# A change to a kernel

A Trainium2 kernel in raw Bass. Each change is traced through the code before it is run; then its result is given, and at the end why.

## The inputs

From the reference program:

~~~python
kernel_name = 'mk_decoder_preln_d1_seqx_r2_47ac77'
~~~

The reference program's inputs, by name, type and shape:

~~~text
x: float32 [16, 224, 512]
ctx_1024: float32 [16, 750, 512]
mask_1x1xSxS2_fk1: float32 [1, 1, 224, 750]
L0_attn_norm_w: float32 [512]
L0_attn_W_in: float32 [512, 2048]
L0_attn_conv_w: float32 [1024, 4]
L0_attn_conv_b: float32 [1024]
L0_attn_W_x: float32 [1024, 96]
L0_attn_W_dt: float32 [64, 1024]
L0_attn_b_dt: float32 [1024]
L0_attn_A_log: float32 [1024, 16]
L0_attn_D: float32 [1024]
L0_attn_W_out: float32 [1024, 512]
L0_xattn_Wq: float32 [512, 512]
L0_xattn_bq: float32 [512]
L0_xattn_Wk: float32 [512, 512]
L0_xattn_bk: float32 [512]
L0_xattn_Wv: float32 [512, 512]
L0_xattn_bv: float32 [512]
L0_xattn_Wo: float32 [512, 512]
L0_xattn_bo: float32 [512]
L0_ffn_w1: float32 [2048, 512]
L0_ffn_b1: float32 [2048]
L0_ffn_w2: float32 [512, 2048]
L0_ffn_b2: float32 [512]
~~~

## The kernel

This version passes the check below. Parts that the changes do not touch are left out, as marked.

~~~python
from contextlib import ExitStack
import numpy as np
import concourse.bass as bass
from concourse import mybir
P = 128
F32 = mybir.dt.float32
F32R = mybir.dt.float32r
ALU = mybir.AluOpType
ACT = mybir.ActivationFunctionType
AX_X = mybir.AxisListType.X
BANK = 512
EPS = 1e-5
NEG_INF_SCALE = -1e9
LOG1P_SMALL = 2.0 ** -8
class Memory:
    def __init__(self, nc, stack, prefix):
        self.nc, self.stack, self.prefix = nc, stack, prefix
    def sbuf(self, name, shape, dtype=F32):
# ... lines 19 to 22 left out
    def inside(self, name, shape, start, dtype=F32):
        return self.nc.alloc_sbuf_tensor_at(self.prefix + name, shape, dtype, offset=start)
    def psum(self, name, shape):
        return self.stack.enter_context(self.nc.psum_tensor(self.prefix + name, shape, F32))
# ... lines 27 to 35 left out
        self.engine, self.sem, self.count = engine, sem, 0
# ... lines 37 to 44 left out
        row = 4 * F
# ... lines 46 to 54 left out
class Early:
    def __init__(self, mem, L, D, DI, R, N, KEYS, F, KC=125):
        TT, KD, M, FT = L // 2, D // P, DI // P, F // P
# ... lines 58 to 74 left out
        row = 4 * D
        assert 4 * KEYS * KD >= 5 * row and KEYS // KC >= 6 and place["wo"] + KD * row >= place["hT"] + 8 * row
        for name, shape, at, dtype in (
            ("x_0", [P, 4, D], place["keys0"], F32), ("x_1", [P, 4, D], place["hT"], F32),
            ("x_2", [P, 4, D], place["hT"] + 4 * row, F32), ("rows", [P, 4, D], place["v0"], F32),
            ("rowsT_hi", [P, KD, 4 * P], place["wq"], F32R), ("rowsT_lo", [P, KD, 4 * P], place["xt0"], F32R),
            *((f"{name}_w2_{i}", [P, D], at, dtype) for name, dtype in (("raw", F32), ("sign", F32R))
              for i, at in enumerate((place["keys0"] + 4 * row, place["v0"] + 4 * row, place["v0"] + 5 * row))),
# ... lines 83 to 87 left out
    engine = steps.engine
# ... lines 89 to 95 left out
def mamba_phase(nc, t, x1_dram, bc_dram, du_dram, k_dram, v_dram, wsum, ident, shared, early):
    B, L, D = t["x"].shape
    TT = L // 2
    KD = D // P
    DI = t["W_out"].shape[0]
    M = DI // P
# ... lines 102 to 110 left out
    PAIRS = M // 2
    SLOTS = G4 * M
    ROW = L + 1
    CHUNK = Q * ROW
    BANKS = 3
    ZS = 3
    XS = 4
    AHEAD = 5
    WINS = len(shared.w_in)
    KC = 125
# ... lines 121 to 131 left out
    with ExitStack() as stack:
        mem = Memory(nc, stack, "a_")
# ... lines 134 to 137 left out
        w_x, w_dt, h, hT, conv, du = (early[name] for name in ("w_x", "w_dt", "h", "scan_hT", "conv", "du"))
# ... lines 139 to 146 left out
        xt = [*(early[f"scan_xt{i}"] for i in range(XS - 1)), mem.sbuf("xt3", [TT, 2, D])]
# ... lines 148 to 167 left out
        S = mem.semaphores(
            "weights", "w_out_in", "w_in0", "w_in1", "w_kv_in", "ctx0", "ctx1",
            "kv_ps", "kv", "kv_out0", "kv_out1",
            "xin0", "xin1", "xin2", "xin3", "xout0", "xout1", "xout2", "xout3", "piece", "bc_stored",
            "bc0", "bc1", "du_out", "rep0", "rep1", "rep2",
            "a_exp", "const", "log_small", "squares", "guess", "gain", "h", "res", "hT_ps", "hT", "x_ps", "z_ps",
# ... lines 174 to 220 left out
        for n, slot in enumerate(kv_slot):
# ... lines 222 to 225 left out
        bank_of = {}
# ... lines 227 to 234 left out
        def rows(buffer):
# ... lines 236 to 238 left out
        def tensor_program():
            freed = [None] * BANKS
            turn = [0]
            def take_bank(unit, sem, value):
                bank = bank_of[unit] = turn[0] % BANKS
                turn[0] += 1
                if freed[bank] is not None:
                    pe.wait_ge(*freed[bank])
                freed[bank] = (S[sem], value)
                return bank
# ... lines 249 to 268 left out
            def project(b, name, pair):
                pe.wait_ge(S["hT"], 2 * (b + 1))
                unit = in_unit(b, name, pair)
# ... lines 272 to 294 left out
            def out_proj(b, i):
                bank = take_bank(("o", b, i), "sum", 2 * b + i + 1)
                pe.wait_ge(S["gated"], b + 1)
                if b == 0:
                    pe.wait_ge(S["w_out_in"], 16)
                for m in range(M):
                    if b == B - 1 and m == LAST:
                        pe.wait_ge(S["gated"], B + 1)
                    mm = pe.matmul(work[0:TT, bank, :], yT[b % 2][:, m, i * TT:(i + 1) * TT], w_out[:, m, :],
                                   start=(m == 0), stop=(m == M - 1))
                mm.then_inc(S["o_ps"], 1)
# ... lines 306 to 352 left out
        def scalar_program():
# ... lines 354 to 371 left out
            def normalise(b):
# ... lines 373 to 375 left out
                for i in range(2):
                    act.activation(h[:, i, :], xt[b % XS][:, i, :], ACT.Identity, scale=rsqrt[:, 1, i:i + 1],
                                   bias=gain[:, 0, i:i + 1]).then_inc(S["h"], 1)
            def scale_residual(b):
                act.wait_ge(S["h"], 2 * (b + 1))
                for i in range(2):
                    e = act.activation(xt[b % XS][:, i, :], xt[b % XS][:, i, :], ACT.Identity, scale=gain[:, 1, i:i + 1],
                                       bias=gain[:, 2, i:i + 1])
# ... lines 384 to 445 left out
            def softplus_parts(b, pair):
# ... lines 447 to 456 left out
                act.activation(view, conv[:, cols, :], ACT.Square, scale=3.0 ** -0.5,
                               bias=series_bias[:]).then_inc(S["square"], 1)
# ... lines 459 to 480 left out
            def load_next(i):
                dst, src, sem = (
# ... lines 483 to 552 left out
        def vector_program():
# ... lines 554 to 564 left out
            def older_taps(b, pair):
                bank = bank_of["x", b, pair]
                dve.wait_ge(S["tap"], PAIRS * b + pair + 1)
# ... lines 568 to 578 left out
            def softplus_series(b, pair):
                cols = slice(2 * pair, 2 * pair + 2)
                series = pair_of_tiles("dt", b, pair)
                dve.wait_ge(S["square"], PAIRS * b + pair + 1)
# ... lines 583 to 585 left out
                dve.scalar_tensor_tensor(
                    out=dt[:, cols, :], in0=series, scalar=LOG1P_SMALL * (LOG1P_SMALL ** 2 / 3 - LOG1P_SMALL / 2 + 1),
                    in1=dt[:, cols, :], op0=ALU.min, op1=ALU.add).then_inc(S["part"], 1)
            def scan_states(g):
# ... lines 590 to 594 left out
                dve.tensor_tensor_scan(state if g % G4 else whole, state, whole, 0.0, ALU.mult,
                                       ALU.add).then_inc(S["scan"], 1)
# ... lines 597 to 603 left out
            def add_y(turn_of):
# ... lines 605 to 608 left out
                dve.tensor_tensor(dst, dst, yps[:, 0:2 * L].rearrange("p (j l) -> p j l", j=2),
                                  ALU.add).then_inc(S["y"], 1)
            def add_residual(b, i):
                bank = bank_of["o", b, i]
                dve.wait_ge(S["o_ps"], 2 * b + i + 1)
                dve.wait_ge(S["res"], b + 1)
                dve.tensor_tensor(xt[b % XS][:, i, :], xt[b % XS][:, i, :], work[0:TT, bank, :],
                                  ALU.add).then_inc(S["sum"], 1)
# ... lines 617 to 626 left out
                dve.tensor_scalar(early["bq"][:], early["bq"][:], SCALE, None, ALU.mult)
# ... lines 628 to 636 left out
            for i in range(DA):
                dve.memset(rows(states[:, i, :])[:, :, 0:1], 0.0).then_inc(S["const"], 1)
# ... lines 639 to 666 left out
        def gpsimd_program():
            steps = Steps(pool, S["pool_step"])
            def squares_of(b):
# ... lines 670 to 674 left out
                pool.tensor_scalar(squares[:, 1, :], mv[:, :, 1], 1.0 + EPS, EPS * EPS, ALU.mult,
                                   ALU.add).then_inc(S["squares"], 1)
# ... lines 677 to 701 left out
            def softplus_sum(b):
                pool.wait_ge(S["part"], PAIRS * (b + 1))
                pool.wait_ge(S["log_part"], PAIRS * (b + 1))
                pool.tensor_tensor(dt, dt, conv[:], ALU.add).then_inc(S["dt"], 1)
# ... lines 706 to 710 left out
            def gate(b):
                pool.wait_ge(S["y"], PAIRS * (b + 1))
                pool.wait_ge(S["zs"], 2 * (b + 1))
                pool.tensor_tensor(yT[b % 2][:], yT[b % 2][:], zs[b % ZS][:], ALU.mult).then_inc(S["gated"], 1)
            def gate_last(tiles, pairs):
                b = B - 1
                pool.wait_ge(S["y"], PAIRS * b + pairs)
# ... lines 718 to 720 left out
            def rsqrt_of_next():
                pool.wait_ge(S["next_stats"], 1)
                pool.tensor_scalar(early["var_eps"][:], early["mv"][:, :, 1], EPS, None, ALU.add).then_inc(S["next_var"], 1)
# ... lines 724 to 748 left out
        def sync_program():
            def load_x(b):
                if b >= XS:
                    sp.wait_ge(S[f"xout{b % XS}"], 16 * (b // XS))
                sp.dma_start(xt[b % XS][:], t["x"][b].rearrange("(i p) d -> p i d", p=TT)).then_inc(S[f"xin{b % XS}"], 16)
# ... lines 754 to 781 left out
            def store_x1(b):
                sp.wait_ge(S["sum"], 2 * (b + 1))
                sp.dma_start(x1_dram[b].rearrange("(i p) d -> p i d", p=TT), xt[b % XS][:]).then_inc(S[f"xout{b % XS}"], 16)
# ... lines 785 to 788 left out
            def load_w_in(b, name, pair):
                unit = in_unit(b, name, pair)
# ... lines 791 to 794 left out
                sp.dma_start(w_in[unit % WINS][:],
                             t["W_in"].rearrange("(k p) m -> p k m", p=P)[:, :, first:first + 2 * P]
                             ).then_inc(S[f"w_in{unit % WINS}"], 16)
# ... lines 798 to 804 left out
            def store_kv(n):
# ... lines 806 to 812 left out
                else:
                    sp.dma_start(v_dram[b, first + half * KC:first + (half + 1) * KC, :],
                                 out[0:KC, :]).then_inc(S[f"kv_out{n % OUTS}"], 16)
# ... lines 816 to 857 left out
def attention_phase(nc, t, x1_dram, x2_dram, k_dram, v_dram, mv_dram, mv2, row_mv, wsum, ident, shared, early, sps):
    B, D, KEYS = t["ctxT"].shape
    L = x1_dram.shape[1]
    TT = L // 2
    KD = D // P
    HEADS = 16
    DH = D // HEADS
    GROUP = P // DH
    GROUPS = HEADS // GROUP
    SLOTS = HEADS
    KC = 125
    CHUNKS = KEYS // KC
    HALF = KEYS // 2
# ... lines 871 to 876 stand in the diff
        mem = Memory(nc, stack, "b_")
        wq, wo, bq, mask, ln, hT = (early[name] for name in ("wq", "wo", "bq", "mask", "ln", "hT"))
        bv = mem.sbuf("bv", [P, KD])
        bv_wide = mem.sbuf("bv_wide", [P, KD, TT])
        bo = mem.sbuf("bo", [P, D])
        stats1, mv1, var_eps, guess, tmp, rstd = (early[n] for n in ("stats", "mv", "var_eps", "guess", "tmp", "rstd"))
        keys = [early["keys0"], mem.sbuf("keys1", [P, GROUPS, KEYS])]
        q32 = [mem.sbuf(f"q32_{i}", [P, L]) for i in range(2)]
        v = [early["v0"], mem.sbuf("v1", [KC, CHUNKS, D])]
        xt = [early["xt0"], mem.sbuf("xt1", [TT, 2, D])]
# ... lines 887 to 893 left out
        rwide = mem.sbuf("rwide", [TT, 2, GROUP, DH])
        pT = [mem.sbuf(f"pT{i}", [KC, 2, GROUP * CHUNKS, TT]) for i in range(2)]
        rb = mem.sbuf("rb", [P, L])
        oT = [mem.sbuf(f"oT{i}", [P, GROUPS, L]) for i in range(2)]
        x2_var, x2_guess, x2_tmp = (mem.sbuf(name, [TT, 2]) for name in ("x2_var", "x2_guess", "x2_tmp"))
        alpha2 = mem.sbuf("alpha2", [P, KD])
        diag = mem.sbuf("diag", [P, KD, P])
        ones = mem.sbuf("ones", [P, P])
# ... lines 902 to 904 left out
        alpha1, alpha2_row, b1, b2 = (early[name] for name in ("alpha1", "alpha2_row", "b1", "b2"))
        rows_in, rows, rowsT = early["x_0"], early["rows"], (early["rowsT_hi"], early["rowsT_lo"])
        F = t["w1"].shape[0]
        FT = F // P
        T = 4 * P
        LAST = (B - 1) * SLOTS
        ROWS_AT = (LAST + 13, LAST + 14, LAST + 17, LAST + 18)
# ... lines 912 to 919 stand in the diff
            "ln", "res", "unit", "hT", "q32", "v0", "v1", "bv", "bo",
            "s_ps", "ttr", "nmax", "exp", "t_ps", "pt_act", "pt_dve",
            "rwide", "rb", "pv", "oT", "x2", "x2_read", "stats", "stats_out", "dve_step", "pool_step",
            "x2_var", "x2_log", "x2_guess", "x2_rstd", "biases", "const", "alpha2", "alpha2_row", "s1", "mv_in0", "mv_in1",
            "rows_in", "w2_in", "w2", "rows", "rows_hi", "rows_lo", "f_ps")
        slots = range(-6, B * SLOTS + SLOTS // 2 + 4)
        unit_of, bank_of = {}, {}
        def buffer_of(block):
            return block % 3 if block < THREE else (block - THREE) % 2
        def used_by(block):
# ... lines 930 to 947 stand in the diff
                freed[bank] = (S[sem], value)
                return bank
            def signal(unit, instruction):
                unit_of[unit] = unit_of.get("last", 0) + 1
                unit_of["last"] = unit_of[unit]
                instruction.then_inc(S["unit"], 1)
            def transpose_h(b, part):
                bank = take_bank(("hT", b, part), "hT", 2 * (b - 1) + part + 1)
# ... lines 956 to 969 stand in the diff
                G = b * GROUPS + g
                bank = take_bank(("q", G, 0), "q32", G + 1)
# ... lines 972 to 978 stand in the diff
                G, i, half = n // GROUP, n // 2 % 2, n % 2
                b, g = G // GROUPS, G % GROUPS
                if b:
                    pe.wait_ge(S[f"k{b % 2}"], 16 * loads(b))
                pe.wait_ge(S["q32"], G + 1)
                if n:
                    pe.wait_ge(S["ttr"], GROUP * n)
                for j in range(GROUP):
                    rows = slice(j * DH, (j + 1) * DH)
                    mm = pe.matmul(sps[0:TT, j, 0:HALF], q32[G % 2][rows, i * TT:(i + 1) * TT],
                                   keys[b % 2][rows, g, half * HALF:(half + 1) * HALF], start=True, stop=True)
                mm.then_inc(S["s_ps"], 1)
# ... lines 991 to 1005 stand in the diff
            def spread_sums(G):
# ... lines 1007 to 1049 stand in the diff
                pe.wait_ge(S["rows_lo"], KD)
                pe.wait_ge(S["ttr"], GROUP * N_ALL)
                for k in range(KD):
                    for part in range(2):
                        mm = pe.matmul(sps[:, f, 0:T], shared.s1[:, k, f * P:(f + 1) * P], rowsT[part][:, k, :],
                                       start=(k == 0 and part == 0), stop=(k == KD - 1 and part == 1))
                mm.then_inc(S["f_ps"], 1)
            for slot in slots:
                before = 3 <= slot <= N_ALL + 2
# ... lines 1059 to 1062 left out
                if 0 <= slot < N_ALL:
                    scores(slot)
                if before:
                    for pair in range(PAIRS):
                        transpose_p(slot - 3, pair)
                for b in range(B):
                    at = slot - b * SLOTS
                    if at in Q_AT:
                        project_q(b, Q_AT.index(at))
# ... lines 1072 to 1079 stand in the diff
                        if 7 <= at - part < 7 + SLOTS and (at - part - 7) % 4 == 0:
                            weigh_v(b, (at - part - 7) // 4, part)
                    if 8 <= at < 8 + SLOTS and (at - 8) % 4 == 0:
# ... lines 1083 to 1087 left out
            pe.wait_ge(S["f_ps"], 3)
        def scalar_program():
            def keep_hT(b, part):
# ... lines 1091 to 1097 stand in the diff
                act.activation(guess[:], var_eps[:], ACT.Ln).then_inc(S["row_log"], 1)
                act.wait_ge(S["row_log"], b)
                act.activation(guess[:], guess[:], ACT.Exp, scale=-0.5).then_inc(S["row_guess"], 1)
            def keep_q(G):
                g = G % GROUPS
# ... lines 1103 to 1109 stand in the diff
                G = block // 2
                head = G % GROUPS * GROUP + j
                act.wait_ge(S["nmax"], block + 1)
                if G >= GROUPS:
                    act.wait_ge(S["rwide"], G - GROUPS + 1)
                scores = sc[buffer_of(block)][:, j, :]
                act.activation(scores, scores, ACT.Exp, scale=-1.0, bias=nmax[:, block % 3, j:j + 1],
                               accum_out=esum[:, block % 2, head:head + 1]).then_inc(S["exp"], 1)
            def keep_pT(m, pair):
                tile = m * PAIRS + pair
                act.wait_ge(S["t_ps"], tile + 1)
                if m >= 2 * GROUP:
                    act.wait_ge(S["pv"], m // GROUP - 1)
                act.activation(place(m, pair), transposed(tile), ACT.Copy).then_inc(S["pt_act"], 1)
            def keep_sums(G):
# ... lines 1125 to 1131 stand in the diff
            def sign_w2(i):
                act.wait_ge(S["w2_in"], 16 * 4)
                act.activation(s2[i][:], raw_w2[i][:], ACT.Sign).then_inc(S["w2"], 1)
            def guess_rsqrt_x2(b):
                act.wait_ge(S["x2_var"], b + 1)
                act.activation(x2_guess[:], x2_var[:], ACT.Ln).then_inc(S["x2_log"], 1)
                act.wait_ge(S["x2_log"], b + 1)
                act.activation(x2_guess[:], x2_guess[:], ACT.Exp, scale=-0.5).then_inc(S["x2_guess"], 1)
# ... lines 1140 to 1146 stand in the diff
                    sign_w1(2 + slot - 3 * SLOTS, 1)
                if slot - LAST - 14 in range(2):
                    sign_w1(slot - LAST - 14, 2)
                if slot - LAST - 10 in range(4):
                    sign_w2(slot - LAST - 10)
                ready = 2 <= slot <= N_ALL + 1
# ... lines 1153 to 1163 left out
                if before:
# ... lines 1165 to 1178 left out
        def vector_program(steps):
            def stats_of_x1(b):
                dve.wait_ge(S[f"xin{b % 2}"], 16 * loads(b))
                for i in range(2):
                    steps.after(dve.bn_stats(stats1[:, i, :], xt[b % 2][:, i, :]))
# ... lines 1184 to 1190 left out
            def normalise(b):
                dve.wait_ge(S["stats1"], b)
                dve.wait_ge(S["rstd"], b)
                if b >= 2:
                    dve.wait_ge(S["unit"], unit_of["hT", b - 1, 1])
                for i in range(2):
                    e = dve.tensor_scalar(ln[:, i, :], xt[b % 2][:, i, :], mv1[:, i, 0:1], rstd[:, i:i + 1],
                                          ALU.subtract, ALU.mult)
                e.then_inc(S["ln"], 1)
            def widen_bv():
                dve.wait_ge(S["bv_in"], 16)
                dve.tensor_copy(bv_wide[:], bv[:].unsqueeze(2).broadcast_to([P, KD, TT])).then_inc(S["bv"], 1)
# ... lines 1203 to 1209 stand in the diff
                dve.wait_ge(S["s_ps"], n + 1)
                if half == 0 and block:
                    dve.wait_ge(S["nmax"], block)
                if half == 0 and block >= 3:
                    dve.wait_ge(S["t_ps"], 2 * PAIRS * (used_by(block) + 1))
                for j in range(GROUP):
                    dve.tensor_tensor_reduce(
                        out=sc[buffer_of(block)][:, j, cols], in0=sps[0:TT, j, 0:HALF], in1=mask[:, block % 2, cols],
                        scale=-1.0, scalar=3.0e38, op0=ALU.add, op1=ALU.min,
# ... lines 1219 to 1223 left out
            def keep_pT(m):
                tile = m * PAIRS + 1
                dve.wait_ge(S["t_ps"], tile + 1)
                if m >= 2 * GROUP:
                    dve.wait_ge(S["pv"], m // GROUP - 1)
                dve.tensor_copy(place(m, 1), transposed(tile)).then_inc(S["pt_dve"], 1)
            def invert_sums(b, g):
                G = b * GROUPS + g
                dve.wait_ge(S["exp"], 2 * GROUP * (G + 1))
                if G:
                    dve.wait_ge(S["unit"], unit_of["r", G - 1, 0])
                steps.after(dve.reciprocal(rsum[:], esum[:, :, g * GROUP:(g + 1) * GROUP]))
                steps.settle()
                for i in range(2):
                    e = dve.tensor_copy(rwide[:, i], rsum[:, i, :].unsqueeze(2).broadcast_to([TT, GROUP, DH]))
                e.then_inc(S["rwide"], 1)
            def scale_o(b, g):
                G = b * GROUPS + g
                dve.wait_ge(S["pv"], G + 1)
# ... lines 1243 to 1254 stand in the diff
                if b:
                    dve.wait_ge(S["stats"], b)
                for i in range(2):
                    e = dve.bn_stats(stats[:, i, :], xt[b % 2][:, i, :])
# ... lines 1259 to 1263 left out
            def scales():
                dve.tensor_scalar(alpha1[:], wsum[:, 0:FT], 1.0 / D, None, ALU.mult)
                dve.tensor_reduce(alpha2[:], wsum[:, FT:].rearrange("p (r c) -> p r c", c=F // D), AX_X,
                                  ALU.add).then_inc(S["alpha2"], 1)
                dve.wait_ge(S["alpha2"], 1)
                for k in range(KD):
                    dve.tensor_scalar(diag[:, k, :], ident[:], alpha2[:, k:k + 1], 1.0 / F, ALU.mult,
                                      ALU.mult).then_inc(S["const"], 1)
# ... lines 1272 to 1278 stand in the diff
                dve.wait_ge(S["pv"], GROUPS * (B - 1))
                for i in range(4):
                    e = dve.tensor_scalar(rows[:, i, :], rows_in[:, i, :], row_mv[:, i, 0:1], row_mv[:, i, 1:2],
                                          ALU.subtract, ALU.mult)
                e.then_inc(S["rows"], 1)
            def split_rows(k):
# ... lines 1285 to 1291 stand in the diff
                if slot == 2:
# ... lines 1293 to 1301 stand in the diff
                    if 9 <= at < 9 + SLOTS and (at - 9) % 4 == 0:
                        scale_o(b, (at - 9) // 4)
                if 0 <= slot < N_ALL:
# ... lines 1305 to 1314 left out
                        row_stats(b)
                if before:
# ... lines 1317 to 1324 stand in the diff
                    split_rows(ROWS_AT.index(slot))
        def gpsimd_program():
            steps = Steps(pool, S["pool_step"])
            def rsqrt_of_rows(b):
# ... lines 1329 to 1331 left out
                pool.tensor_scalar(var_eps[:], mv1[:, :, 1], EPS, None, ALU.add).then_inc(S["row_var"], 1)
# ... lines 1333 to 1337 left out
            def rsqrt_of_x2(b):
# ... lines 1339 to 1341 left out
                pool.tensor_scalar(x2_var[:], mv2[:, 2 * b:2 * b + 2, 1], EPS, None, ALU.add).then_inc(S["x2_var"], 1)
# ... lines 1343 to 1345 left out
            def add_bo(b):
                if b:
                    pool.wait_ge(S["ln"], b)
                else:
                    pool.wait_ge(S["bo"], 1)
# ... lines 1351 to 1362 left out
        def sync_program():
            def load_x1(b):
# ... lines 1365 to 1367 left out
                sp.dma_start(xt[b % 2][:], x1_dram[b].rearrange("(i p) d -> p i d", p=TT)).then_inc(S[f"xin{b % 2}"], 16)
# ... lines 1369 to 1372 left out
            def store_x2(b):
                sp.wait_ge(S["x2"], 2 * (b + 1))
                sp.dma_start(x2_dram[b].rearrange("(i p) d -> p i d", p=TT), xt[b % 2][:]).then_inc(S[f"xout{b % 2}"], 16)
# ... lines 1376 to 1379 left out
            def load_v(b):
                if b >= 2:
                    sp.wait_ge(S["pv"], GROUPS * (b - 1))
                sp.dma_start(v[b % 2][:], v_dram[b].rearrange("(c p) d -> p c d", p=KC)).then_inc(S[f"v{b % 2}"], 16)
            def load_w1(half):
                if half == 0:
                    sp.wait_ge(S["t_ps"], 2 * PAIRS * THREE)
# ... lines 1387 to 1389 left out
            def load_mv(first, last, sem):
                sp.wait_ge(S["stats_out"], 16 * -(-last * P // L))
                sp.dma_start(row_mv[:, first:last, :],
                             mv_dram.rearrange("b l c -> (b l) c").rearrange("(n p) c -> p n c", p=P)[:, first:last, :]
                             ).then_inc(S[sem], 16)
# ... lines 1395 to 1398 left out
            def load_w2():
                sp.wait_ge(S["pv"], GROUPS * (B - 1))
# ... lines 1401 to 1429 left out
        act.dma_start(bv[:], t["bv"]).then_inc(S["bv_in"], 16)
        act.dma_start(bo[:], t["bo"].partition_broadcast(P)).then_inc(S["bo_in"], 16)
# ... lines 1432 to 1440 left out
def ffn_phase(nc, t, x2_dram, mv_dram, out, row_mv, ident, shared, early, first_s2, stored, sps):
    B, L, D = x2_dram.shape
    TILES = 4
    T = TILES * P
    STEPS = B * L // T
    KD = D // P
# ... lines 1447 to 1451 left out
    with ExitStack() as stack:
        mem = Memory(nc, stack, "c_")
        s1 = shared.s1
        QUARTER = F // D
        b1, b2, alpha1, alpha2_row = (early[name] for name in ("b1", "b2", "alpha1", "alpha2_row"))
# ... lines 1457 to 1460 left out
        xt = [early[f"x_{i}"] for i in range(3)]
        ln = early["rows"]
        hT = [[early["rowsT_hi"], early["rowsT_lo"]], [mem.sbuf(f"hT1_{n}", [P, KD, T], F32R) for n in ("hi", "lo")]]
# ... lines 1464 to 1466 left out
        fps, tps = sps[:, 0:3, :], sps[:, 3, :]
        ops = mem.psum("ops", [P, TILES, BANK])
        S = mem.semaphores(
            *(f"w2_{a}" for a in range(1, KD)), "xin0", "xin1", "xin2", "xout0", "xout1", "xout2", "mv_in", "sign", "ln", "res", "h_ps", "h_hi", "h_lo", "f_ps", "gelu", "g_hi", "g_lo", "o_ps", "o_tile", "prod", "sum", "sum_dve")
# ... lines 1471 to 1538 left out
        def scalar_program():
# ... lines 1540 to 1542 left out
            def keep_h(c, k):
# ... lines 1544 to 1549 left out
                act.activation(hT[c % 2][0][:, k, :], tps[:, 0:T], ACT.Copy).then_inc(S["h_hi"], 1)
            def gelu(n):
# ... lines 1552 to 1556 left out
                act.activation(g32[n % 2][:], fps[:, n % 3, 0:T], ACT.Gelu, scale=alpha1[:, f:f + 1],
                               bias=b1[:, f:f + 1]).then_inc(S["gelu"], 1)
# ... lines 1559 to 1567 left out
        def vector_program():
# ... lines 1569 to 1579 left out
            def split_h(c, k):
                hi, lo = hT[c % 2]
                dve.wait_ge(S["h_hi"], (c - 1) * KD + k + 1)
                dve.tensor_tensor(lo[:, k, :], tps[:, 0:T], hi[:, k, :].bitcast(F32), ALU.subtract).then_inc(S["h_lo"], 1)
# ... lines 1584 to 1588 left out
            def scale_out(c):
                for i in range(TILES):
# ... lines 1591 to 1594 left out
                    dve.tensor_tensor(prod[i][:], ops[:, i, :], alpha2_row[:], ALU.mult).then_inc(S["prod"], 1)
                    if c == STEPS - 1 and i % 2:
                        dve.wait_ge(S["prod"], m + 1)
                        dve.wait_ge(S["res"], c + 1)
                        dve.tensor_tensor(xt[c % 3][:, i, :], xt[c % 3][:, i, :], prod[i][:],
                                          ALU.add).then_inc(S["sum_dve"], 1)
# ... lines 1601 to 1611 left out
        def gpsimd_program():
# ... lines 1613 to 1622 left out
            def add_out(c):
                pool.wait_ge(S["res"], c + 1)
                for i in range(0, TILES, 2 if c == STEPS - 1 else 1):
                    m = c * TILES + i
                    pool.wait_ge(S["prod"], m + 1)
                    pool.tensor_tensor(xt[c % 3][:, i, :], xt[c % 3][:, i, :], prod[i][:],
                                       ALU.add).then_inc(S["sum"], 1)
# ... lines 1630 to 1681 left out
def decoder_layer(nc, t, out):
    B, L, D = t["x"].shape
    TT = L // 2
# ... lines 1685 to 1693 left out
    with ExitStack() as stack:
        mem = Memory(nc, stack, "")
        ident = mem.sbuf("ident", [P, P])
# ... lines 1697 to 1702 left out
        sps = mem.psum("sps", [P, 4, BANK])
# ... lines 1704 to 1706 left out
def kernel(**inputs):
# ... lines 1708 to 1721 left out
    arrays = {"x": i["x"], "ctxT": i["ctx_1024"].transpose(0, 2, 1), "mask": i["mask_1x1xSxS2_fk1"][0, 0],
              "ident": np.eye(P, dtype=np.float32), "fold": np.tile(np.eye(32, dtype=np.float32), (4, 1)), **mamba, **xattn, **ffn}
# ... lines 1724 to 1731 left out
~~~

## The check

Each version is built for the chip and then run in the instruction-level simulator with its race detector on. The run must end, and the outputs must be finite and agree with the reference within bounds. A version can fail by a data race, a semaphore race, a deadlock, NaN or inf, wrong values, a read of memory that it has not written, or a refusal by the build. The simulator fills memory that was never written with NaN and refuses most reads of bytes that still belong to an earlier tile. The race detector takes semaphore waits and drains, with what follows from them, as order. Queue order serves between TensorE's matmuls and transposes, except in the row-tile case below; on another engine it does not order a compute instruction's write after an earlier compute instruction's read, whatever the distance. It also counts as data races, when nothing orders them, two engines on one PSUM bank and 32-partition quadrant, reads included; two matmuls from different row tiles of one tiling mode into one bank and quadrant; and two Pool instructions in which different Q7 cores both read or both write the same 16 partitions, the cores being counted from each operand's start partition. A wait on an engine's compute instruction covers its earlier compute instructions. Most reads of SBUF or PSUM bytes last written under another tensor's name are refused, padding included.

## Change 1, to the kernel above

~~~diff
--- before.py
+++ after.py
@@ -871,6 +871,7 @@
     PAIRS = CHUNKS // 2
     SCALE = float(DH) ** -0.5
     N_ALL = B * SLOTS
+    BANKS = 3
     assert KC * CHUNKS == KEYS and CHUNKS % 2 == 0 and 2 * L <= BANK
     pe, act, dve, pool, sp = nc.tensor, nc.scalar, nc.vector, nc.gpsimd, nc.sync
     with ExitStack() as stack:
@@ -912,8 +913,8 @@
         Q_AT = (-2, 1, 5, 9)
         THREE = LAST // 2 + 3
         assert THREE % 3 == 0 and (GROUP * KEYS <= 2 * F)
-        tps = mem.psum("tps", [P, 2, BANK])
-        ups = mem.psum("ups", [P, 2, BANK])
+        tps = mem.psum("tps", [P, BANKS, BANK])
+        ups = mem.psum("ups", [P, BANK])
         S = mem.semaphores(
             "bv_in", "bo_in", "w1_in", "k0", "k1",
             "xin0", "xin1", "xout0", "xout1", "stats1", "row_var", "row_log", "row_guess", "rstd",
@@ -930,18 +931,21 @@
             return next((n for n in range(block - 1, -1, -1) if buffer_of(n) == buffer_of(block)), None)
         def loads(b):
             return b // 2 + b % 2
-        def pairs_of(tile):
-            return tile // PAIRS, tile % PAIRS
         def place(m, pair):
             first = m % 2 * 2 * CHUNKS + 4 * pair
             return pT[m // GROUP % 2][:, m // 2 % 2, first:first + 4, :]
         def transposed(tile):
-            return tps[0:KC, tile % 2, 0:4 * TT].rearrange("p (c l) -> p c l", c=4)
+            return tps[0:KC, bank_of["t", tile], 0:4 * TT].rearrange("p (c l) -> p c l", c=4)
         def tensor_program():
-            freed = [None, None]
+            freed = [None] * BANKS
             count = [0]
+            wide = []
+            def take_wide(sem, value):
+                if wide:
+                    pe.wait_ge(*wide[-1])
+                wide.append((S[sem], value))
             def take_bank(unit, sem, value):
-                bank = bank_of[unit] = count[0] % 2
+                bank = bank_of[unit] = count[0] % BANKS
                 count[0] += 1
                 if freed[bank] is not None:
                     pe.wait_ge(*freed[bank])
@@ -956,14 +960,14 @@
                 pe.wait_ge(S["ln"], b)
                 for k2 in range(2):
                     for i in range(2):
-                        mm = pe.transpose(ups[:, bank, k2 * L + i * TT:k2 * L + (i + 1) * TT],
+                        mm = pe.transpose(tps[:, bank, k2 * L + i * TT:k2 * L + (i + 1) * TT],
                                           ln[:, i, (2 * part + k2) * P:(2 * part + k2 + 1) * P], ident[0:TT, 0:TT])
                 signal(("hT", b, part), mm)
             def value_bias():
                 bank = take_bank("bv", "bo", 1)
                 pe.wait_ge(S["bv"], 1)
                 for k in range(KD):
-                    mm = pe.matmul(ups[0:TT, bank, :], bv_wide[:, k, :], wo[:, k, :],
+                    mm = pe.matmul(tps[0:TT, bank, :], bv_wide[:, k, :], wo[:, k, :],
                                    start=(k == 0), stop=(k == KD - 1))
                 signal("bv", mm)
             def project_q(b, g):
@@ -972,7 +976,7 @@
                 if b:
                     pe.wait_ge(S["hT"], 2 * b)
                 for k in range(KD):
-                    mm = pe.matmul(ups[:, bank, 0:L], wq[:, k, g * P:(g + 1) * P], hT[:, k, :],
+                    mm = pe.matmul(tps[:, bank, 0:L], wq[:, k, g * P:(g + 1) * P], hT[:, k, :],
                                    start=(k == 0), stop=(k == KD - 1))
                 signal(("q", G, 0), mm)
             def scores(n):
@@ -991,15 +995,13 @@
             def transpose_p(m, pair):
                 tile = m * PAIRS + pair
                 pe.wait_ge(S["exp"], 2 * m + (1 if pair == 0 else 2))
-                if tile >= 2:
-                    n, before = pairs_of(tile - 2)
-                    if before == 1:
-                        pe.wait_ge(S["pt_dve"], n + 1)
-                    else:
-                        pe.wait_ge(S["pt_act"], 2 * n + before // 2 + 1)
+                if pair == 1:
+                    bank = take_bank(("t", tile), "pt_dve", m + 1)
+                else:
+                    bank = take_bank(("t", tile), "pt_act", 2 * m + pair // 2 + 1)
                 for c in range(4):
                     head, chunk = divmod(4 * pair + c, CHUNKS)
-                    mm = pe.transpose(tps[0:KC, tile % 2, c * TT:(c + 1) * TT],
+                    mm = pe.transpose(tps[0:KC, bank, c * TT:(c + 1) * TT],
                                       sc[buffer_of(m // 2)][:, 2 * (m % 2) + head, chunk * KC:(chunk + 1) * KC],
                                       ident[0:TT, 0:TT])
                 mm.then_inc(S["t_ps"], 1)
@@ -1007,43 +1009,42 @@
                 bank = take_bank(("r", G, 0), "rb", G + 1)
                 pe.wait_ge(S["rwide"], G + 1)
                 for i in range(2):
-                    mm = pe.matmul(ups[:, bank, i * TT:(i + 1) * TT], rwide[:, i].rearrange("p j d -> p (j d)"),
+                    mm = pe.matmul(tps[:, bank, i * TT:(i + 1) * TT], rwide[:, i].rearrange("p j d -> p (j d)"),
                                    ident[0:TT, 0:TT], start=True, stop=True)
                 signal(("r", G, 0), mm)
             def weigh_v(b, g, part):
                 G = b * GROUPS + g
                 if part == 0:
-                    take_bank(("pv", G, 0), "oT", G + 1)
+                    take_wide("oT", G + 1)
                     pe.wait_ge(S["pt_act"], 2 * GROUP * (G + 1))
                     pe.wait_ge(S["pt_dve"], GROUP * (G + 1))
                     if b:
                         pe.wait_ge(S[f"v{b % 2}"], 16 * loads(b))
-                bank = bank_of["pv", G, 0]
                 for c in range(part * CHUNKS // 2, (part + 1) * CHUNKS // 2):
                     for j in range(GROUP):
-                        mm = pe.matmul(ups[j * DH:(j + 1) * DH, bank, 0:L],
+                        mm = pe.matmul(ups[j * DH:(j + 1) * DH, 0:L],
                                        v[b % 2][:, c, (g * GROUP + j) * DH:(g * GROUP + j + 1) * DH],
                                        pT[G % 2][:, :, j * CHUNKS + c, :], start=(c == 0), stop=(c == CHUNKS - 1))
                 if part:
                     mm.then_inc(S["pv"], 1)
             def out_proj(b, i):
-                bank = take_bank(("o", b, i), "x2", 2 * b + i + 1)
+                take_wide("x2", 2 * b + i + 1)
                 pe.wait_ge(S["oT"], GROUPS * (b + 1))
                 for g in range(GROUPS):
-                    mm = pe.matmul(ups[0:TT, bank, :], oT[b % 2][:, g, i * TT:(i + 1) * TT], wo[:, g, :],
+                    mm = pe.matmul(ups[0:TT, :], oT[b % 2][:, g, i * TT:(i + 1) * TT], wo[:, g, :],
                                    start=(g == 0), stop=(g == GROUPS - 1))
                 signal(("o", b, i), mm)
             def spread_alpha():
                 bank = take_bank("alpha", "alpha2_row", 1)
                 pe.wait_ge(S["const"], KD + 1)
                 for k in range(KD):
-                    mm = pe.matmul(ups[:, bank, k * P:(k + 1) * P], ones[:], diag[:, k, :], start=True, stop=True)
+                    mm = pe.matmul(tps[:, bank, k * P:(k + 1) * P], ones[:], diag[:, k, :], start=True, stop=True)
                 signal("alpha", mm)
             def transpose_rows(k):
                 bank = take_bank(("rows", k), "rows_lo", k + 1)
                 pe.wait_ge(S["rows"], 1)
                 for i in range(4):
-                    mm = pe.transpose(ups[:, bank, i * P:(i + 1) * P], rows[:, i, k * P:(k + 1) * P], ident[:])
+                    mm = pe.transpose(tps[:, bank, i * P:(i + 1) * P], rows[:, i, k * P:(k + 1) * P], ident[:])
                 signal(("rows", k), mm)
             def hidden(f):
                 pe.wait_ge(S["s1"], KD)
@@ -1072,8 +1073,8 @@
                     if at == -3 and b:
                         transpose_h(b, 0)
                         transpose_h(b, 1)
-                    if at - SLOTS - 6 in range(2):
-                        out_proj(b, at - SLOTS - 6)
+                    if at - SLOTS - 5 in range(2):
+                        out_proj(b, at - SLOTS - 5)
                 for b in range(B):
                     at = slot - b * SLOTS
                     for part in range(2):
@@ -1091,7 +1092,7 @@
                 act.wait_ge(S["unit"], unit_of["hT", b, part])
                 act.wait_ge(S["unit"], unit_of["q", b * GROUPS - 1, 0])
                 act.activation(hT[:, 2 * part:2 * part + 2, :],
-                               ups[:, bank_of["hT", b, part], 0:2 * L].rearrange("p (k l) -> p k l", k=2),
+                               tps[:, bank_of["hT", b, part], 0:2 * L].rearrange("p (k l) -> p k l", k=2),
                                ACT.Copy).then_inc(S["hT"], 1)
             def guess_rsqrt(b):
                 act.wait_ge(S["row_var"], b)
@@ -1103,7 +1104,7 @@
                 act.wait_ge(S["unit"], unit_of["q", G, 0])
                 if G >= 2:
                     act.wait_ge(S["s_ps"], GROUP * (G - 1))
-                act.activation(q32[G % 2][:], ups[:, bank_of["q", G, 0], 0:L], ACT.Identity, bias=bq[:, g:g + 1],
+                act.activation(q32[G % 2][:], tps[:, bank_of["q", G, 0], 0:L], ACT.Identity, bias=bq[:, g:g + 1],
                                scale=SCALE).then_inc(S["q32"], 1)
             def exponential(n):
                 block, j = n // GROUP, n % GROUP
@@ -1125,7 +1126,7 @@
                 act.wait_ge(S["unit"], unit_of["r", G, 0])
                 if G:
                     act.wait_ge(S["oT"], G)
-                act.activation(rb[:], ups[:, bank_of["r", G, 0], 0:L], ACT.Copy).then_inc(S["rb"], 1)
+                act.activation(rb[:], tps[:, bank_of["r", G, 0], 0:L], ACT.Copy).then_inc(S["rb"], 1)
             def sign_w1(k, loaded):
                 act.wait_ge(S["w1_in"], 16 * loaded)
                 act.activation(shared.s1[:, k, :], shared.raw_1[:, k, :], ACT.Sign).then_inc(S["s1"], 1)
@@ -1140,7 +1141,7 @@
             def keep_rows(k):
                 act.wait_ge(S["unit"], unit_of["rows", k])
                 act.wait_ge(S["unit"], unit_of["q", B * GROUPS - 1, 0])
-                act.activation(rowsT[0][:, k, :], ups[:, bank_of["rows", k], :], ACT.Copy).then_inc(S["rows_hi"], 1)
+                act.activation(rowsT[0][:, k, :], tps[:, bank_of["rows", k], :], ACT.Copy).then_inc(S["rows_hi"], 1)
             for slot in slots:
                 before = 3 <= slot <= N_ALL + 2
                 if slot - 3 * SLOTS in range(2):
@@ -1203,7 +1204,7 @@
             def fold_bv():
                 dve.wait_ge(S["unit"], unit_of["bv"])
                 dve.wait_ge(S["bo_in"], 16)
-                dve.tensor_tensor(bo[0:TT, :], bo[0:TT, :], ups[0:TT, bank_of["bv"], :], ALU.add).then_inc(S["bo"], 1)
+                dve.tensor_tensor(bo[0:TT, :], bo[0:TT, :], tps[0:TT, bank_of["bv"], :], ALU.add).then_inc(S["bo"], 1)
             def negate_and_mask(n):
                 block, half = n // 2, n % 2
                 cols = slice(half * HALF, (half + 1) * HALF)
@@ -1243,12 +1244,12 @@
                 dve.wait_ge(S["rb"], G + 1)
                 if b >= 2:
                     dve.wait_ge(S["unit"], unit_of["o", b - 2, 1])
-                dve.tensor_tensor(oT[b % 2][:, g, :], ups[:, bank_of["pv", G, 0], 0:L], rb[:],
+                dve.tensor_tensor(oT[b % 2][:, g, :], ups[:, 0:L], rb[:],
                                   ALU.mult).then_inc(S["oT"], 1)
             def add_residual(b, i):
                 dve.wait_ge(S["unit"], unit_of["o", b, i])
                 dve.wait_ge(S["res"], b + 1)
-                dve.tensor_tensor(xt[b % 2][:, i, :], xt[b % 2][:, i, :], ups[0:TT, bank_of["o", b, i], :],
+                dve.tensor_tensor(xt[b % 2][:, i, :], xt[b % 2][:, i, :], ups[0:TT, :],
                                   ALU.add).then_inc(S["x2"], 1)
             def row_stats(b):
                 dve.wait_ge(S["x2"], 2 * (b + 1))
@@ -1272,7 +1273,7 @@
                 dve.memset(ones[:], 1.0).then_inc(S["const"], 1)
             def keep_alpha():
                 dve.wait_ge(S["unit"], unit_of["alpha"])
-                dve.tensor_copy(alpha2_row[:], ups[:, bank_of["alpha"], 0:D]).then_inc(S["alpha2_row"], 1)
+                dve.tensor_copy(alpha2_row[:], tps[:, bank_of["alpha"], 0:D]).then_inc(S["alpha2_row"], 1)
             def normalise_rows():
                 dve.wait_ge(S["rows_in"], 16)
                 dve.wait_ge(S["mv_in0"], 16)
@@ -1285,7 +1286,7 @@
                 dve.wait_ge(S["rows_hi"], k + 1)
                 dve.wait_ge(S["unit"], unit_of["hT", B - 1, 1])
                 dve.wait_ge(S["xout0"], 16 * (B // 2))
-                dve.tensor_tensor(rowsT[1][:, k, :], ups[:, bank_of["rows", k], :], rowsT[0][:, k, :].bitcast(F32),
+                dve.tensor_tensor(rowsT[1][:, k, :], tps[:, bank_of["rows", k], :], rowsT[0][:, k, :].bitcast(F32),
                                   ALU.subtract).then_inc(S["rows_lo"], 1)
             for slot in slots:
                 before = 3 <= slot <= N_ALL + 2
@@ -1293,9 +1294,9 @@
                     widen_bv()
                 if slot == 4:
                     scales()
-                if slot == 7:
+                if slot == 6:
                     keep_alpha()
-                if slot == 5:
+                if slot == 3:
                     fold_bv()
                 for b in range(B):
                     at = slot - b * SLOTS
@@ -1317,8 +1318,8 @@
                     keep_pT(slot - 3)
                 for b in range(B):
                     at = slot - b * SLOTS
-                    if at - SLOTS - 6 in range(2):
-                        add_residual(b, at - SLOTS - 6)
+                    if at - SLOTS - 5 in range(2):
+                        add_residual(b, at - SLOTS - 5)
                 if slot == LAST + 10:
                     normalise_rows()
                 if slot in ROWS_AT:
~~~

### Trace

1. The hunks, in order.
 - `BANKS = 3` added in `attention_phase`.
 - `tps` grows from two banks to three; `ups` shrinks from two banks to one `[P, BANK]`.
 - `pairs_of` removed; `transposed` reads `bank_of["t", tile]`; `freed` gets three entries; new `take_wide`; `take_bank` turns modulo 3.
 - `transpose_h`, `value_bias`, `project_q` write `tps`.
 - `transpose_p` drops its own wait and calls `take_bank`.
 - `spread_sums`, `spread_alpha`, `transpose_rows` write `tps`; `weigh_v` and `out_proj` use `take_wide` and the one-bank `ups`.
 - `out_proj` on the PE moves from `at` 22, 23 to 21, 22.
 - `keep_hT`, `keep_q`, `keep_sums`, `keep_rows` read `tps`.
 - `fold_bv`, `keep_alpha`, `split_rows` read `tps`; `scale_o` and `add_residual` read `ups` without a bank index.
 - `keep_alpha` moves from slot 7 to 6, `fold_bv` from 5 to 3, `add_residual` from 22, 23 to 21, 22.

2. Space. `sps` is `[P, 4, BANK]`, so four banks. New `tps` is three and `ups` one: 4 + 3 + 1 = 8, as 4 + 2 + 2 was. The Trainium skill's PSUM page gives eight banks of 2 KiB, 512 fp32 each. No slice is wider than 512 columns: `ups[0:TT, :]` is 512 against `wo` rows of D = 512 (HEADS 16; `sign_w2` and KD = 4 give D = 512), `tps[..., 0:2 * L]` is bounded by `2 * L <= BANK`. Each matmul stays in one bank. Only ACT and DVE read PSUM here, and each DVE instruction has one PSUM input. Closed.

3. Numbers. DH = 32, GROUP = 4, GROUPS = 4, SLOTS = 16. Two `pt_act` and one `pt_dve` per m mean PAIRS = 3. `THREE % 3 == 0` fits B = 16, with LAST = 240.

4. Transpose release values. Does each tile name its true reader? Pair 1 is read by DVE `keep_pT(m)`, which increments `pt_dve` to m + 1: `take_bank(("t", tile), "pt_dve", m + 1)`. Pair 0 gives `pt_act` 2m + 1, pair 2 gives 2m + 2, matching the removed formula `2 * n + before // 2 + 1`. The removed wait covered the tile two back; `freed[bank]` now covers the unit three back, whichever kind it is. The reader finds the same bank through `bank_of["t", tile]`, filled while the tensor program is traced, which `unit_of` and `bank_of` already needed. All four transposes fill `0:4 * TT` before `t_ps` rises, so no unwritten column is read.

5. First trips. q(0,0) at slot -2 takes bank 0, q(0,1) at slot 1 bank 1. If the bias comes later, slot 3 gives t0 bank 2, t1 bank 0 (waits `q32` 1), t2 bank 1 (waits `q32` 2). If the bias precedes the tiles, t2 instead lands on the bias bank and waits `bo` 1. Both waits name earlier consumers.

6. Does the move of `fold_bv` close a loop? DVE now waits for `unit_of["bv"]` at the top of slot 3, before `negate_and_mask(3)`. The `value_bias` call is among the left-out lines (1059 to 1062 precede `scores`). `widen_bv` is at DVE slot 2. For a call at slot 2, 3, or 4 ahead of `scores(4)`, the PE reaches it needing only `ttr` of scores up to 2, done by DVE slot 2. t2 behind it waits `bo`, which DVE gives at the top of slot 3. A call behind `scores(4)` would wait on `ttr` 16 and lock; the printed lines do not show one. The old slot 5 would have locked for a call at slot 3, because `negate_and_mask(4)` needs `scores(4)` behind t2; the move answers that.

7. `keep_alpha` at slot 6. `scales` runs at DVE slot 4, so `spread_alpha` can issue from slot 4 on. With a call at slot 5, the third tile of slot 5 reuses its bank and waits `alpha2_row`; DVE in slot 5 needs `scores(5)` and pair 1, both ahead of that tile, then reaches `keep_alpha`. With slot 6 ahead of `scores(6)` it also closes. A call at slot 4 would lock: t2 of slot 4 waits for slot 6 while DVE slot 5 needs `scores(5)`. The call's slot is left out.

8. Middle trip, sums. At `at` = 8 the PE does `weigh_v` part 1, then (in left-out lines) `spread_sums`. At 9 come t0, t1, and t2 on the sum's bank, waiting `rb` G + 1. `keep_sums` waits `unit` for r and `oT` G, both past. Is `keep_sums` ahead of ACT's `keep_pT(m, 2)` of slot 9? Its place in the ACT loop is left out. DVE's `scale_o` at the top of slot 9 waits `rb`, so early placement suits the kernel, but no printed line fixes it.

9. q at `at` 5 is followed by three tiles at `at` 6; from batch 1 on the third waits `q32`. `keep_q(2)` waits `s_ps` 4, met at slot 3. `transpose_h` at `at` = -3 (13 of the previous batch) takes two banks; at 14 t1 and t2 wait `hT`. `keep_hT` waits the previous batch's last q, issued at `at` = 9. The data dependencies contain no cycle; only ACT's queue place could, and it is left out.

10. Single wide bank. Batch 0: pv parts at 7/8, 11/12, 15/16, 19/20. pv G + 1 waits `oT` G + 1, from `scale_o` at 9, 13, 17. `out_proj(0, 0)` at 21 waits `oT` 4, from `scale_o` at the top of DVE slot 21. `out_proj(0, 1)` at 22 waits `x2` 1, from `add_residual(0, 0)` at the end of DVE slot 21. Batch 1's pv at slot 23 waits `x2` 2, from slot 22. So each writer waits the last reader, and no wide unit sits between parts 0 and 1 of another: `out_proj` falls at 5 and 6 of the next batch, pv parts there at 3/4 and 7/8. The Trainium skill's PSUM page says a `first_mm` clears bits over the bank and quadrants written; four j groups write four different quadrants, so none clears another's.

11. Does the earlier `out_proj` break its operands? It waits `oT` GROUPS * (b + 1) explicitly. `scale_o` for b + 2 still waits `unit_of["o", b, 1]`, recomputed by `signal`. `add_residual` waits `unit` and `res`; coming earlier on DVE it stays ahead of `row_stats(b)`. Batch 15's work at slots 261 and 262 lies within `slots`, which ends at 256 + 8 + 3 = 267. No race.

12. Last trips. `split_rows` waits `xout0` 128, fed by `store_x2(14)` after `x2` 30, at slot 224 + 22 = 246, before LAST + 13 = 253. The rows bank frees on `rows_lo`, which itself waits `rows_hi`, so ACT's read is covered too. In slot 254 the PE tiles wait on `split_rows(0)`, queued at DVE slot 253 and not behind them.

13. Collision. The Trainium skill warns to guard PSUM by bank, not address. Every ring bank has one unit at a time: write, signalled read, release wait. ACT and DVE share a bank only in the rows unit, ordered by `rows_hi`. This closes on `pe.wait_ge(*freed[bank])`.

14. Weighing. No printed line shows a race, bad value or refused operand. The riskiest new access is the third tile of a slot reusing a bank just given to r, q or hT; its data safety closes on `freed[bank]`, and its progress depends on ACT placements left out. The moved `fold_bv` and `keep_alpha` are consistent with a ring that has been thought through. The forecast is a pass, with deadlock the chief alternative.

Verdict before the run: it passes the check (chance of passing: 72 in 100).

### Result

The version passed the check. It also gave the right result on a Trainium2 chip.

## Why change 1 passed

A near version failed with a data race:

~~~text
PsumBankConflict: PSUM bank conflict (core 0): DVE READ(sps) and the earlier PE WRITE(sps) both use PSUM bank 0, partitions 0-31, and nothing orders them: the earlier instruction is PE instruction #4909 and engine DVE is only synchronized with PE instructions through #4900.
Prior Instruction I-19232 :  PE Matmult wait:S[b_exp]>=2 out=[dt.float32@sps_set+384:[[2048, 125], [1, 112]]] in=[dt.float32@ident_set:[[128, 112], [1, 112]], dt.float32@b_sc0_set+1000:[[3000, 112], [1, 125]]] start_tensor_calc=True stop_tensor_calc=True is_transpose=True tile_size=(128, 128) tile_position=(0, 0) 
[cut]
~~~

From that version to this one (the hunks that bear on the fault; 21 others are left out):

~~~diff
--- before.py
+++ after.py
@@ -872,6 +872,5 @@
     SCALE = float(DH) ** -0.5
     N_ALL = B * SLOTS
-    SPARE = 384
-    assert PAIRS == 3 and HALF <= SPARE and SPARE + TT <= BANK
+    BANKS = 3
     assert KC * CHUNKS == KEYS and CHUNKS % 2 == 0 and 2 * L <= BANK
     pe, act, dve, pool, sp = nc.tensor, nc.scalar, nc.vector, nc.gpsimd, nc.sync
@@ -937,12 +936,15 @@
             return pT[m // GROUP % 2][:, m // 2 % 2, first:first + 4, :]
         def transposed(tile):
-            if tile % PAIRS == 2:
-                return sps[0:KC, :, SPARE:SPARE + TT]
-            return tps[0:KC, tile % PAIRS, 0:4 * TT].rearrange("p (c l) -> p c l", c=4)
+            return tps[0:KC, bank_of["t", tile], 0:4 * TT].rearrange("p (c l) -> p c l", c=4)
         def tensor_program():
-            freed = [None, None]
+            freed = [None] * BANKS
             count = [0]
+            wide = []
+            def take_wide(sem, value):
+                if wide:
+                    pe.wait_ge(*wide[-1])
+                wide.append((S[sem], value))
             def take_bank(unit, sem, value):
-                bank = bank_of[unit] = count[0] % 2
+                bank = bank_of[unit] = count[0] % BANKS
                 count[0] += 1
                 if freed[bank] is not None:
@@ -994,11 +996,11 @@
                 tile = m * PAIRS + pair
                 pe.wait_ge(S["exp"], 2 * m + (1 if pair == 0 else 2))
-                if m and pair == 1:
-                    pe.wait_ge(S["pt_dve"], m)
-                elif m:
-                    pe.wait_ge(S["pt_act"], 2 * (m - 1) + pair // 2 + 1)
+                if pair == 1:
+                    bank = take_bank(("t", tile), "pt_dve", m + 1)
+                else:
+                    bank = take_bank(("t", tile), "pt_act", 2 * m + pair // 2 + 1)
                 for c in range(4):
                     head, chunk = divmod(4 * pair + c, CHUNKS)
-                    mm = pe.transpose(transposed(tile)[:, c, :],
+                    mm = pe.transpose(tps[0:KC, bank, c * TT:(c + 1) * TT],
                                       sc[buffer_of(m // 2)][:, 2 * (m % 2) + head, chunk * KC:(chunk + 1) * KC],
                                       ident[0:TT, 0:TT])
~~~

The easiest break is in `transpose_p`. PE refills a bank while ACT or DVE still reads it, because transposes now share three `tps` banks with projections and sums. `pe.wait_ge(*freed[bank])` holds it: each unit registers the semaphore value of its last reader, and `transposed` finds the bank by `bank_of["t", tile]`. `take_wide` does the same for `ups`.

The near version put pair 2 in `sps[0:KC, :, SPARE:SPARE + TT]`. Its message shows a transpose waiting `S[b_exp]>=2` and reading `b_sc0_set+1000`. That is m = 0, pair 2, head 1, chunk 2 (750 + 250). The DVE reader is likely `negate_and_mask(3)`, whose `s_ps` wait covers PE only through #4900; two tiles of four transposes, then one more, give #4909. The columns are disjoint (384 onward against `0:HALF`, 375), but the message's rule, and the PSUM page's, is bank and 32-partition quadrant.

For m = 0 that version's write waited only on `exp`, and for later m also on `pt_act`; neither covers DVE's read of the newest scores. Here no transpose in `attention_phase` writes `sps`; its score writers wait `pe.wait_ge(S["ttr"], GROUP * n)`. The kernel before the change also kept pair 2 in `tps`.

The trace in hindsight. The forecast was right. Steps 4, 10 and 13 decided it: release values name the true last reader in `tps`, `ups` and the rows unit. Recounted: three tiles per slot against three banks, `oT` 4 at slot 21, `x2` 2 at slot 22, and `slots` ending at 267 all hold.

Steps 6, 7 and 8 rested on left-out call places for the bias, alpha and `keep_sums`. Step 9's ACT order, step 11's `row_stats` slot and step 12's `transpose_rows` slot were left out too. The pass settles that none of these deadlocks in the simulator, and the chip run gave the right result. The trace did not say that no transpose in `attention_phase` writes `sps`, which is what the near version broke.

To carry over. When PSUM tiles are moved between banks, check every other engine that reads or writes any column of the new bank in the same quadrants, and that waits or drains, with what follows from them, order that access and the new write, whichever comes first: for a read ahead of the write, for example, by the reader's own semaphore or, as with `rows_lo` here, by one raised after a wait for it. Disjoint columns do not help.
